# A change to a kernel

A Trainium2 kernel in Tile for eight cores. Each change is traced through the code before it is run; then its result is given, and at the end why.

## The inputs

From the reference program:

~~~python
kernel_name = 'mk_vit_tower_d1_tok_img256_r4_5d82d7'
~~~

The reference program's inputs, by name, type and shape, before any split over the cores:

~~~text
x: bfloat16 [64, 64, 64, 3]
L0_tok_fc0_w: bfloat16 [3, 32]
L0_tok_fc0_b: bfloat16 [32]
L0_tok_sw0: bfloat16 [32, 32, 20, 20]
L0_tok_cw0: bfloat16 [32, 32]
L0_tok_cb0: bfloat16 [32]
L0_tok_sw1: bfloat16 [32, 32, 20, 20]
L0_tok_cw1: bfloat16 [32, 32]
L0_tok_cb1: bfloat16 [32]
L0_tok_sw2: bfloat16 [32, 32, 20, 20]
L0_tok_cw2: bfloat16 [32, 32]
L0_tok_cb2: bfloat16 [32]
L0_tok_sw3: bfloat16 [32, 32, 20, 20]
L0_tok_cw3: bfloat16 [32, 32]
L0_tok_cb3: bfloat16 [32]
L0_tok_fc1_w: bfloat16 [32, 64]
L0_tok_fc1_b: bfloat16 [64]
L0_tok_fc2_w: bfloat16 [64, 1]
L0_tok_fc2_b: bfloat16 [1]
L0_attn_W_Q: bfloat16 [64, 64]
L0_attn_W_K: bfloat16 [64, 64]
L0_attn_W_V: bfloat16 [64, 64]
L0_ffn_gate_w: bfloat16 [64, 64]
L0_ffn_lattice_weights: bfloat16 [64, 64, 64]
L0_ffn_out_w: bfloat16 [64, 64]
L0_ffn_out_b: bfloat16 [64]
L0_ffn_ln_g: bfloat16 [64]
L0_ffn_ln_b: bfloat16 [64]
~~~

## The kernel

This version passes the check below.

~~~python
import numpy as np
import concourse.bass as bass
from concourse import mybir
DT = mybir.dt
F16, F32, BF16 = DT.float16, DT.float32, DT.bfloat16
ACTF = mybir.ActivationFunctionType
OP = mybir.AluOpType
AX = mybir.AxisListType
RS = 16.0
def input_shard_spec():
    return {"x": (("core_a", "core_b", "hbm"), None, None, None)}
def _constants():
    g5, q4 = np.arange(5), np.arange(4)
    hh, w32 = np.arange(64), np.arange(32)
    sgn = lambda s, t: -1.0 if (s and t) else 1.0
    kx_gq = (q4[None, :] * 5 + g5[:, None]).reshape(-1)
    th = 2 * np.pi * np.outer(hh, kx_gq) / 64
    e_h = np.stack([np.cos(th), -np.sin(th)], 1) / 8
    a1 = np.zeros((2, 64, 2, 2, 20))
    for t in range(2):
        for s in range(2):
            a1[t, :, s] = sgn(s, t) * e_h
    a1 = a1.reshape(128, 80)
    ky_sk = np.array([[2 * k + s for k in range(10)] for s in range(2)])
    def e_w(ph):
        return np.stack([np.stack([np.cos(ph), -np.sin(ph)], -1), np.stack([np.sin(ph), np.cos(ph)], -1)], -2) / 8
    a2 = np.zeros((32, 4, 2, 2, 10, 4, 2))
    for s in range(2):
        e = e_w(2 * np.pi * np.outer(w32, ky_sk[s]) / 64)
        for b in range(4):
            a2[:, b, s, :, :, b, :] = e.transpose(0, 2, 1, 3)
    a2 = a2.reshape(128, 320)
    a2x = a2.reshape(32, 4, 320).reshape(4, 8, 4, 320).transpose(0, 2, 1, 3).reshape(128, 320)
    dm = np.zeros((2, 10, 2, 2, 2, 2, 2, 32))
    for s in range(2):
        for k in range(10):
            ky = ky_sk[s, k]
            c = (1.0 if ky == 0 else 2.0) / 8
            ph = 2 * np.pi * ky * w32 / 64
            for b in range(2):
                dm[s, k, b, 0, b, s, 0] = c * np.cos(ph)
                dm[s, k, b, 0, b, s, 1] = c * np.sin(ph)
                dm[s, k, b, 1, b, s, 0] = -c * np.sin(ph)
                dm[s, k, b, 1, b, s, 1] = c * np.cos(ph)
    d_pad = np.zeros((128, 256))
    d_pad[:80] = dm.reshape(80, 256)
    gm = np.zeros((2, 2, 32, 2, 64))
    for s in range(2):
        for t in range(2):
            gm[s, 0, :20, t] = sgn(s, t) * np.cos(th).T / 8
            gm[s, 1, :20, t] = -sgn(s, t) * np.sin(th).T / 8
    gm = gm.reshape(128, 128)
    perm = np.zeros((128, 128))
    for b in range(4):
        for c in range(32):
            perm[b * 32 + c, c * 4 + b] = 1
    ident = np.eye(128)
    mbd = np.zeros((128, 4))
    for b in range(4):
        mbd[b * 32:b * 32 + 32, b] = 1
    m24 = np.zeros((128, 2, 4))
    for r in range(24):
        m24[r, r // 12, r % 4] = 1
    m24 = m24.reshape(128, 8)
    mhf = np.zeros((128, 2))
    mhf[:64, 0] = 1
    mhf[64:, 1] = 1
    lm = np.zeros((128, 8, 4))
    for b in range(4):
        for w in range(8):
            lm[b * 24 + w * 3:b * 24 + w * 3 + 3, w, b] = 1
    lm = lm.reshape(128, 32)
    parts = dict(a1=a1, m24=m24, ident=ident, a2x=a2x, mbd=mbd, mhf=mhf, lm=lm, d=d_pad, a2=a2, g=gm, perm=perm)
    off, o = {}, 0
    for k, v in parts.items():
        off[k] = (o, o + v.shape[1])
        o += v.shape[1]
    pack = np.concatenate(list(parts.values()), 1).astype(np.float16)
    D = 64
    inv = 1.0 / 10000.0 ** (np.arange(0, D, 2) / D)
    pos = np.arange(64)
    ang = pos[:, None] * inv[None]
    base = (np.arange(0, D, 2) + 0.4 * D) / (1.4 * D)
    sc = base[None] ** (pos[:, None] / 512.0)
    rep = lambda a: np.repeat(a, 2, axis=1).T
    tabs = []
    for f in (np.cos, np.sin):
        for scale in (sc, 1.0 / sc):
            tabs.append(rep(f(ang) * scale) * RS)
    rope = np.stack(tabs, 1)
    rope = np.concatenate([rope, rope], 0).reshape(128, 256)
    df = pos[None, :] - pos[:, None]
    dec = np.where(df >= 0, 0.96875 ** np.maximum(df, 0), 0.0)
    dt128 = np.zeros((128, 128))
    dt128[:64, :64] = dec
    dt128[64:, 64:] = dec
    tail = np.concatenate([rope, dt128], 1).astype(np.float32)
    return pack, off, tail
def kernel(tc, ins, outs):
    _body(tc, ins, outs)
def _body(tc, ins, outs, dbg=None):
    nc = tc.nc
    I = {k.replace("L0_tok_", "").replace("L0_attn_", "").replace("L0_ffn_", ""): v for k, v in ins.items()}
    pack_np, off, tail_np = _constants()
    NP = pack_np.shape[1]
    pack_d = nc.inline_tensor(pack_np, name="kc_pack")
    tail_d = nc.inline_tensor(tail_np, name="kc_tail")
    from contextlib import ExitStack
    es = ExitStack()
    with es:
        cp = es.enter_context(tc.sbuf_pool(name="const", bufs=1))
        wk = es.enter_context(tc.sbuf_pool(name="work", bufs=2))
        pw = es.enter_context(tc.psum_pool(name="pw", bufs=2))
        pz = es.enter_context(tc.psum_pool(name="pz", bufs=2))
        def ps(shape, dtype=F32, g=0):
            return pw.tile(shape, dtype, name="w%d" % g, tag="w%d" % g)
        pack = cp.tile([128, NP], F16, name="pack")
        C = lambda n, r=128: pack[:r, off[n][0]:off[n][1]]
        NA, NB = off["a2x"][1], off["d"][1]
        act0 = cp.tile([128, 1], F32, name="act0")
        nc.vector.memset(act0[:], 0.0)
        nc.scalar.activation(act0[:], act0[:], ACTF.Gelu)
        xn = cp.tile([128, 2, 4, 96], BF16, name="xn")
        for gm in range(2):
            for t in range(2):
                (nc.sync if t == 0 else nc.scalar).dma_start(
                    out=xn[64 * t:64 * t + 64, gm],
                    in_=I["x"].rearrange("(b g) h w c -> g h b (w c)", g=2)[gm, :, :, 96 * t:96 * t + 96])
        nc.sync.dma_start(out=pack[:, :NA], in_=pack_d[:, :NA])
        raws = []
        def load_raw(l, engs):
            raw = wk.tile([128, 32, 100], BF16, name="raw", tag="raw")
            raws.append(raw)
            for q in range(4):
                engs[q].dma_start(
                    out=raw[32 * q:32 * q + 32], in_=I["sw%d" % l][:, :, 5 * q:5 * q + 5, :].rearrange("i o g k -> i o (g k)"))
        rep_ap = lambda ap, n: ap.unsqueeze(0).to_broadcast([n] + list(ap.shape))
        col = lambda n: I[n].rearrange("(c o) -> c o", o=1)
        load_raw(0, [nc.sync, nc.sync, nc.gpsimd, nc.gpsimd])
        f0r = cp.tile([24, 32], BF16, name="f0r")
        for r in range(2):
            nc.scalar.dma_start(out=f0r[12 * r:12 * r + 12], in_=I["fc0_w"][:, :].unsqueeze(1).to_broadcast([3, 4, 32]))
        nc.scalar.dma_start(out=pack[:, NA:NB], in_=pack_d[:, NA:NB])
        f0T = cp.tile([32, 3], BF16, name="f0T")
        nc.scalar.dma_start(out=f0T[:], in_=I["fc0_w"].rearrange("a c -> c a"), allow_slow_non_contiguous=True)
        cwr = cp.tile([128, 4, 32], BF16, name="cwr")
        cbr = cp.tile([128, 4], BF16, name="cbr")
        c0b = cp.tile([128, 1], BF16, name="c0b")
        for l in range(4):
            nc.scalar.dma_start(out=cwr[:, l, :], in_=rep_ap(I["cw%d" % l][:, :], 4))
        nc.sync.dma_start(out=c0b[:], in_=rep_ap(col("fc0_b"), 4))
        for l in range(4):
            nc.sync.dma_start(out=cbr[:, l:l + 1], in_=rep_ap(col("cb%d" % l), 4))
        nc.sync.dma_start(out=pack[:, NB:], in_=pack_d[:, NB:])
        load_raw(1, [nc.sync] * 4)
        fc1r = cp.tile([128, 64], BF16, name="fc1r")
        nc.sync.dma_start(out=fc1r[:], in_=rep_ap(I["fc1_w"][:, :], 4))
        f1b = cp.tile([128, 1], BF16, name="f1b")
        nc.sync.dma_start(out=f1b[:], in_=rep_ap(col("fc1_b"), 2))
        f2r = cp.tile([128, 1], BF16, name="f2r")
        nc.sync.dma_start(out=f2r[:], in_=rep_ap(I["fc2_w"][:, :], 2))
        f2b = cp.tile([128, 1], BF16, name="f2b")
        nc.sync.dma_start(out=f2b[:], in_=col("fc2_b").to_broadcast([128, 1]))
        tailc = cp.tile([128, 384], F32, name="tailc")
        nc.sync.dma_start(out=tailc[:], in_=tail_d[:, :])
        rope = tailc[:, :256].rearrange("p (f k s) -> p f k s", f=2, k=2)
        decay = tailc[:, 256:384]
        wmoe = cp.tile([128, 32, 64], BF16, name="wmoe")
        nc.sync.dma_start(out=wmoe[:], in_=I["lattice_weights"].rearrange("(p e) d f -> (e d) p f", e=2))
        wr = cp.tile([128, 3, 64], BF16, name="wr")
        for j, n in enumerate(("W_Q", "W_K", "W_V")):
            nc.sync.dma_start(out=wr[:, j], in_=rep_ap(I[n][:, :], 2))
        gw = cp.tile([64, 2, 2, 64], BF16, name="gw")
        for j, n in enumerate(("gate_w", "out_w")):
            nc.sync.dma_start(out=gw[:, j], in_=I[n][:, :].unsqueeze(1).to_broadcast([64, 2, 64]))
        vecs = cp.tile([128, 3, 64], BF16, name="vecs")
        for j, n in enumerate(("out_b", "ln_g", "ln_b")):
            nc.sync.dma_start(out=vecs[:, j], in_=I[n].rearrange("(o c) -> o c", o=1).to_broadcast([128, 64]))
        wbds = [cp.tile([128, 100, 128], BF16, name="wbd%d" % i) for i in range(2)]
        nc.vector.memset(wbds[0][:, :65], 0.0)
        nc.gpsimd.memset(wbds[0][:, 65:], 0.0)
        U = [cp.tile([128, 64, 32, 2], F16, name="U%d" % g) for g in range(2)]
        for g in range(2):
            nc.gpsimd.memset(U[g][:, :, 20:32, :], 0.0)
        nc.gpsimd.memset(wbds[1][:], 0.0)
        def w0_part(eng, q, m0, m1):
            sl = slice(32 * q, 32 * q + 32)
            o, i_ = wbds[0][sl, m0:m1, 32 * q:32 * q + 32], raws[0][sl].rearrange("p o m -> p m o")[:, m0:m1]
            if eng is nc.scalar:
                eng.copy(o, i_)
            else:
                eng.tensor_copy(o, i_)
        def build_w(l):
            raw, wb = raws[l], wbds[l % 2]
            for q in range(4):
                sl = slice(32 * q, 32 * q + 32)
                nc.gpsimd.tensor_copy(wb[sl, :, 32 * q:32 * q + 32], raw[sl].rearrange("p o m -> p m o"))
        with tc.manual_schedule(engines={mybir.EngineType.DVE}):
            xo = cp.tile([128, 2, 4, 4, 24], BF16, name="xo")
            for gm in range(2):
                for hb in range(2):
                    nc.vector.tensor_copy(xo[:, gm, :, 2 * hb:2 * hb + 2],
                                          xn[:, gm].rearrange("p (b h) (j x) -> p h j b x", h=2, j=4)[:, hb])
            xof = xo[:].rearrange("p g j b x -> p g (j b x)")
            pt = ps([128, 2, 3, 80])
            for gm in range(2):
                for ch in range(3):
                    nc.tensor.matmul(pt[:, gm, ch], xof[:, gm].rearrange("p (m c) -> p c m", c=3)[:, ch], C("a1"), start=True, stop=True)
            f0bd = cp.tile([24, 2, 4, 32], BF16, name="f0bd")
            nc.vector.tensor_tensor(f0bd[:].rearrange("p g q c -> p (g q) c"), f0r[:].unsqueeze(1).to_broadcast([24, 8, 32]),
                                    C("m24", 24).unsqueeze(2).to_broadcast([24, 8, 32]), op=OP.mult)
            S10 = cp.tile([128, 2, 2, 5, 2, 3, 4], F16, name="S10")
            for gm in range(2):
                nc.vector.tensor_copy(S10[:, :, :, :, gm].rearrange("p s r g c q -> p c (s r g) q"),
                                      pt[:, gm].rearrange("p c (m q) -> p c m q", q=4))
            w0_part(nc.vector, 3, 0, 50)
            A2x = C("a2x").rearrange("p (s r n) -> p s r n", s=2, r=2)
            S3 = cp.tile([24, 5, 160], F16, name="S3")
            for (g0, g1) in ((0, 3), (3, 5)):
                pt = ps([24, g1 - g0, 2, 80], g=1)
                for g in range(g0, g1):
                    for sp in range(2):
                        for r in range(2):
                            nc.tensor.matmul(pt[:, g - g0, sp], S10[:, sp, r, g].rearrange("p m c q -> p (m c q)"), A2x[:, sp, r],
                                             start=(r == 0), stop=(r == 1))
                nc.vector.tensor_copy(S3[:, g0:g1].rearrange("p g n -> p (g n)"), pt[:].rearrange("p g s n -> p (g s n)"))
            S2 = cp.tile([128, 100, 2, 8], F16, name="S2", tag="S2")
            S2L = {0: S2}
            def fwd0(gm):
                for (g0, g1) in ((0, 3), (3, 5)):
                    pt = ps([128, g1 - g0, 160], g=gm)
                    nc.tensor.matmul(pt[:].rearrange("p g n -> p (g n)"), f0bd[:, gm].rearrange("p q c -> p (q c)"),
                                     S3[:, g0:g1].rearrange("p g n -> p (g n)"), start=True, stop=True)
                    nc.vector.tensor_copy(S2[:, 20 * g0:20 * g1, gm], pt[:].rearrange("p g (m x) -> p (g m) x", x=8))
            fwd0(0)
            w0_part(nc.vector, 0, 0, 100)
            w0_part(nc.vector, 1, 0, 50)
            fwd0(1)
            w0_part(nc.scalar, 2, 0, 100)
            w0_part(nc.scalar, 3, 50, 100)
            w0_part(nc.scalar, 1, 50, 100)
            identb = cp.tile([128, 128], BF16, name="identb")
            nc.vector.tensor_copy(identb[:], C("ident"))
            cwT = cp.tile([128, 4, 32], BF16, name="cwT")
            nc.vector.transpose(cwT[:].rearrange("p l o -> p (l o)"), cwr[:].rearrange("p l o -> p (l o)"))
            cwbd = cp.tile([128, 4, 4, 32], BF16, name="cwbd")
            for l in range(4):
                nc.vector.tensor_tensor(cwbd[:, l], cwT[:, l].unsqueeze(1).to_broadcast([128, 4, 32]),
                                        C("mbd").unsqueeze(2).to_broadcast([128, 4, 32]), op=OP.mult)
            f0rep = cp.tile([32, 32, 3], BF16, name="f0rep")
            nc.vector.tensor_copy(f0rep[:], f0T[:].unsqueeze(1).to_broadcast([32, 32, 3]))
            pt = ps([96, 32])
            nc.tensor.matmul(pt[:], f0rep[:].rearrange("p a b -> p (a b)"), cwT[:32, 0, :], start=True, stop=True)
            wc0 = cp.tile([96, 32], F16, name="wc0")
            nc.vector.tensor_copy(wc0[:], pt[:])
            L0 = wk.tile([96, 8, 4, 32], F16, name="L0", tag="y")
            nc.vector.tensor_tensor(L0[:].rearrange("p w b o -> p (w b) o"), wc0[:].unsqueeze(1).to_broadcast([96, 32, 32]),
                                    C("lm", 96).unsqueeze(2).to_broadcast([96, 32, 32]), op=OP.mult)
            XT = wk.tile([96, 2, 4, 128], BF16, name="XT", tag="y")
            pt = ps([96, 2, 4, 128], BF16, g=1)
            for gm in range(2):
                for j in range(4):
                    nc.tensor.transpose(pt[:, gm, j], xof[:, gm, 96 * j:96 * j + 96], identb[:])
            nc.vector.tensor_copy(XT[:], pt[:])
        def late_setup():
            fb = cp.tile([128, 2, 64], BF16, name="fc1bd")
            for h in range(2):
                sl = slice(64 * h, 64 * h + 64)
                nc.gpsimd.tensor_tensor(fb[sl], fc1r[sl].unsqueeze(1).to_broadcast([64, 2, 64]),
                                        C("mbd")[sl, 2 * h:2 * h + 2].unsqueeze(2).to_broadcast([64, 2, 64]), op=OP.mult)
            f2 = cp.tile([128, 2], BF16, name="fc2bd")
            nc.gpsimd.tensor_tensor(f2[:], f2r[:].to_broadcast([128, 2]), C("mhf"), op=OP.mult)
            w5 = cp.tile([128, 5, 2, 64], BF16, name="wqk")
            for j in range(3):
                nc.gpsimd.tensor_tensor(w5[:, 2 * j], wr[:, j].unsqueeze(1).to_broadcast([128, 2, 64]),
                                        C("mhf").unsqueeze(2).to_broadcast([128, 2, 64]), op=OP.mult)
            for j in (0, 2):
                src = w5[:, j].rearrange("p h (k two) -> p (h k) two", two=2)
                dst = w5[:, j + 1].rearrange("p h (k two) -> p (h k) two", two=2)
                nc.gpsimd.tensor_scalar(dst[:, :, 0], src[:, :, 1], -1.0, None, op0=OP.mult)
                nc.gpsimd.tensor_copy(dst[:, :, 1], src[:, :, 0])
            gwT = cp.tile([128, 2, 64], BF16, name="gwT")
            pt = ps([128, 2, 64], BF16)
            for j in range(2):
                nc.tensor.transpose(pt[:, j], gw[:, j].rearrange("p r d -> p (r d)"), identb[:64, :64])
            nc.vector.tensor_copy(gwT[:], pt[:])
            return fb[:].rearrange("p h f -> p (h f)"), f2, w5[:].rearrange("p j h f -> p j (h f)"), gwT
        Bs = cp.tile([128, 5], F32, name="Bs")
        cs = cp.tile([128, 6], F32, name="cs")
        c16h = cp.tile([128, 6], F16, name="c16h")
        w00 = cp.tile([32, 4, 4, 32], BF16, name="w00")
        def bias_layer(l):
            rhs = c0b[:] if l == 0 else c16h[:, l:l + 1]
            pt = ps([128, 1])
            nc.gpsimd.tensor_copy(w00[:, l], raws[l][:32, :, 0].unsqueeze(1).to_broadcast([32, 4, 32]))
            nc.tensor.matmul(pt[:], cwbd[:, l].rearrange("p b o -> p (b o)"), rhs, start=True, stop=False)
            nc.tensor.matmul(pt[:], w00[:, l].rearrange("p b o -> p (b o)"), rhs[:32], start=False, stop=True)
            nc.vector.tensor_tensor(Bs[:, l:l + 1], pt[:], cbr[:, l:l + 1], op=OP.add)
            nc.scalar.activation(cs[:, l + 1:l + 2], Bs[:, l:l + 1], ACTF.Gelu)
            nc.vector.tensor_copy(c16h[:, l + 1:l + 2], cs[:, l + 1:l + 2])
        dC = [cp.tile([128, 32, 128], F16, name="dC%d" % g) for g in range(2)]
        Uf = [u[:].rearrange("p m k t -> p m (k t)").bitcast(F32) for u in U]
        A2 = C("a2").rearrange("p (s r n) -> p s r n", s=2, r=2)
        Dm = C("d", 80).rearrange("p (b n) -> p b n", b=2)
        def warm(dst, n):
            nc.tensor.matmul(dst, C("ident"), C("a2")[:, :n], start=True, stop=True, skip_group_check=True)
        def fwd(l, gm):
            d = dC[gm]
            xP = wk.tile([128, 32, 32, 4], F16, name="xP", tag="xP")
            for j in range(4):
                pt = ps([128, 8, 32, 4], F16, g=gm)
                for w in range(8):
                    nc.tensor.transpose(pt[:, w].rearrange("p c b -> p (c b)"), d[:, 8 * j + w], C("perm"))
                nc.vector.tensor_copy(xP[:, :, 8 * j:8 * j + 8, :], pt[:].rearrange("p w c b -> p c w b"))
                yield 0.7
            S1 = wk.tile([128, 2, 2, 20, 32], F16, name="S1", tag="S1")
            S1v = S1[:].rearrange("p s r k c -> p c (s r k)")
            for c0 in range(0, 32, 6):
                n = min(6, 32 - c0)
                pt = ps([128, 6, 80], g=gm)
                for _ in range(1):
                    warm(pt[:, :4].rearrange("p c k -> p (c k)"), 320)
                for c in range(n):
                    nc.tensor.matmul(pt[:, c], xP[:, c0 + c].rearrange("p w b -> p (w b)"), C("a1"), start=True, stop=True)
                if (c0 // 6) % 2 == 1:
                    nc.scalar.copy(S1v[:, c0:c0 + n], pt[:, :n])
                else:
                    nc.vector.tensor_copy(S1v[:, c0:c0 + n], pt[:, :n])
                yield 0.45
            if l not in S2L:
                S2L[l] = cp.tile([128, 100, 2, 8], F16, name="S2", tag="S2")
            for (g0, g1) in ((0, 3), (3, 5)):
                pt = ps([128, g1 - g0, 2, 80], g=gm)
                for g in range(g0, g1):
                    for s in range(2):
                        for r in range(2):
                            nc.tensor.matmul(pt[:, g - g0, s], S1[:, s, r, 4 * g:4 * g + 4].rearrange("p q c -> p (q c)"), A2[:, s, r],
                                             start=(r == 0), stop=(r == 1))
                (nc.scalar.copy if g0 == 0 else nc.vector.tensor_copy)(
                    S2L[l][:, 20 * g0:20 * g1, gm], pt[:].rearrange("p g s (k x) -> p (g s k) x", x=8))
                yield 0.5
        def spectral(l):
            wb, S2 = wbds[l % 2], S2L[l]
            Mx = cp.tile([128, 5, 4, 80], F16, name="Mx", tag="Mx")
            for g in range(5):
                pt = ps([128, 320], g=g % 2)
                for _ in range(0):
                    warm(pt[:], 320)
                for s in range(2):
                    for k in range(10):
                        m = s * 10 + k
                        nc.tensor.matmul(pt[:, 16 * m:16 * m + 16], wb[:, g * 20 + 2 * k + s], S2[:, g * 20 + m].rearrange("p g x -> p (g x)"),
                                         start=True, stop=True)
                (nc.scalar.copy if g % 2 == 0 else nc.vector.tensor_copy)(
                    Mx[:, g].rearrange("p c (m x) -> p c m x", x=4), pt[:].rearrange("p (m c x) -> p c m x", c=4, x=4))
            return Mx
        def inverse(gm, Mx):
            TM = wk.tile([80, 2, 5, 128], F16, name="TM", tag="TM")
            for bp in range(2):
                pt = ps([80, 5, 128], F16, g=gm)
                for g in range(5):
                    nc.tensor.transpose(pt[:, g], Mx[:, g, 2 * gm + bp], C("ident"))
                nc.vector.tensor_copy(TM[:, bp], pt[:])
                yield 0.5
            Z = wk.tile([128, 32, 128], F16, name="Z", tag="Z")
            Zf = Z[:].bitcast(F32)
            for b in range(4):
                for h in range(2):
                    pt = ps([128, 10, 32], g=gm)
                    nc.tensor.matmul(pt[:].rearrange("p k o -> p (k o)"), Dm[:, b % 2],
                                     TM[:, b // 2].rearrange("p g m -> p (g m)")[:, 320 * h:320 * h + 320], start=True, stop=True)
                    nc.scalar.copy(U[gm][:, 16 * b:16 * b + 16, 10 * h:10 * h + 10, :].rearrange("p o k t -> p k o t"),
                                   pt[:].rearrange("p k (o t) -> p k o t", t=2))
                nc.vector.transpose(Zf[:, :, 16 * b:16 * b + 16].rearrange("p w m -> p m w"), Uf[gm][:, 16 * b:16 * b + 16])
                yield 0.8
            return Z
        def back(l, gm, Z):
            d = dC[gm]
            for j in range(4):
                pt = pz.tile([128, 2, 4, 128], F32, name="z", tag="z")
                for k in range(2):
                    bank = pt[:, k]
                    w0 = j * 8 + k * 4
                    if l == 0:
                        for w in range(4):
                            nc.tensor.matmul(bank[:, w], L0[:, k * 4 + w].rearrange("p b o -> p (b o)"), XT[:, gm, j],
                                             start=(w == 0), stop=False, skip_group_check=True)
                    else:
                        nc.tensor.matmul(bank.rearrange("p w m -> p (w m)"), cwbd[:, l].rearrange("p b o -> p (b o)"),
                                         d[:, w0:w0 + 4].rearrange("p w m -> p (w m)"), start=True, stop=False, skip_group_check=True)
                for k in range(2):
                    for w in range(4):
                        nc.tensor.matmul(pt[:, k, w], Z[:, j * 8 + k * 4 + w], C("g"), start=False, stop=True, skip_group_check=True)
                x32 = wk.tile([128, 1024], F32, name="x32", tag="x32")
                nc.scalar.activation(x32[:], pt[:].rearrange("p a w m -> p (a w m)"), ACTF.Gelu, bias=Bs[:, l:l + 1])
                o = d[:, 8 * j:8 * j + 8].rearrange("p w m -> p (w m)")
                nc.vector.tensor_scalar(o, x32[:], cs[:, l + 1:l + 2], None, op0=OP.subtract)
                yield 1.4
        def head_bias():
            fc1bd, fc2bd, _, _ = late["w"]
            pt = ps([128, 1])
            nc.tensor.matmul(pt[:], fc1bd[:64], c16h[:64, 4:5], start=True, stop=True)
            nc.vector.tensor_tensor(Bs[:, 4:5], pt[:], f1b[:], op=OP.add)
            nc.scalar.activation(cs[:, 5:6], Bs[:, 4:5], ACTF.Gelu)
            nc.vector.tensor_copy(c16h[:, 5:6], cs[:, 5:6])
            pt = ps([128, 1])
            nc.tensor.matmul(pt[:], c16h[:64, 5:6].to_broadcast([64, 128]), fc2bd[:64, 0:1], start=True, stop=True)
            cst = cp.tile([128, 1], F32, name="cst")
            nc.vector.tensor_tensor(cst[:], pt[:], f2b[:], op=OP.add)
            lnbc = cp.tile([128, 64], F32, name="lnbc")
            nc.gpsimd.tensor_scalar(lnbc[:], vecs[:, 2], cst[:], None, op0=OP.add)
            return lnbc
        small = es.enter_context(tc.sbuf_pool(name="small", bufs=2))
        mhalf = cp.tile([128, 2], F32, name="mhalf")
        nc.gpsimd.memset(mhalf[:], -0.5)
        def head(gm):
            fc1bd, fc2bd, _, _ = late["w"]
            d = dC[gm]
            ph = [ps([128, 64], g=gm) for _ in range(2)]
            def fc1(n):
                pt = pz.tile([128, 2, 4, 128], F32, name="z", tag="z")
                for b in range(2):
                    for hb in range(2):
                        nc.tensor.matmul(pt[64 * b:64 * b + 64, hb].rearrange("p w m -> p (w m)"), fc1bd[64 * hb:64 * hb + 64, 64 * b:64 * b + 64],
                                         d[64 * hb:64 * hb + 64, 4 * n:4 * n + 4].rearrange("p w m -> p (w m)"),
                                         start=True, stop=True, skip_group_check=True)
                return pt
            def act(pt):
                x32 = wk.tile([128, 1024], F32, name="x32", tag="x32")
                nc.scalar.activation(x32[:], pt[:].rearrange("p a w m -> p (a w m)"), ACTF.Gelu, bias=Bs[:, 4:5])
                return x32
            pts = [fc1(0), fc1(1)]
            x32 = act(pts[0])
            yield 1.1
            for n in range(8):
                cur = x32
                if n + 1 < 8:
                    x32 = act(pts[n + 1])
                y = wk.tile([128, 2, 4, 2, 64], F16, name="y", tag="y")
                nc.vector.tensor_scalar(y[:].rearrange("p b w t h -> p (b w t h)"), cur[:], cs[:, 5:6], None, op0=OP.subtract)
                if n + 2 < 8:
                    pts.append(fc1(n + 2))
                yield 0.75
                for w in range(4):
                    for t in range(2):
                        for b in range(2):
                            for hb in range(2):
                                nc.tensor.matmul(ph[b][64 * hb:64 * hb + 64, t * 32 + 4 * n + w:t * 32 + 4 * n + w + 1],
                                                 y[64 * b:64 * b + 64, hb, w, t], fc2bd[64 * b:64 * b + 64, b:b + 1],
                                                 start=True, stop=True, skip_group_check=True)
                yield 0.4
            return ph
        def stats(k, src):
            mv = small.tile([128, 2, 2], F32, name="mv", tag="mv%d" % k)
            ve = small.tile([128, 2], F32, name="ve", tag="ve%d" % k)
            sts = [small.tile([128, 6], F32, name="st%d" % b, tag="st%d_%d" % (k, b)) for b in range(2)]
            for b in range(2):
                nc.vector.bn_stats(sts[b][:], src[b])
            for b in range(2):
                nc.vector.bn_aggr(mv[:, b], sts[b][:])
            nc.vector.tensor_scalar(ve[:], mv[:, :, 1], 1e-5, None, op0=OP.add)
            return mv, ve
        def rstd(k, ve):
            rs = small.tile([128, 2], F32, name="rs", tag="rs%d" % k)
            nc.gpsimd.tensor_tensor(rs[:], ve[:], mhalf[:], op=OP.pow)
            return rs
        def tail(gm, ph, lnbc, res):
            _, _, wqk, gwT = late["w"]
            mv, ve = stats(0, [ph[0][:], ph[1][:]])
            rs = rstd(0, ve)
            Hd = small.tile([128, 2, 64], F32, name="Hd", tag="Hd")
            for b in range(2):
                nc.vector.tensor_copy(Hd[:, b], ph[b][:])
            yield 1.9
            hn = small.tile([128, 2, 64], F16, name="hn", tag="hn")
            for b in range(2):
                nc.vector.tensor_scalar(hn[:, b], Hd[:, b], mv[:, b, 0:1], rs[:, b:b + 1], op0=OP.subtract, op1=OP.mult)
            yield 0.5
            pt = ps([128, 128], F16, g=gm)
            nc.tensor.transpose(pt[:], hn[:].rearrange("p b d -> p (b d)"), C("ident"))
            yield 0.3
            hT = small.tile([128, 128], F16, name="hT", tag="hT")
            nc.vector.tensor_copy(hT[:], pt[:])
            yield 0.3
            pq = ps([128, 4, 128], g=gm)
            for j in range(4):
                nc.tensor.matmul(pq[:, j], wqk[:, j], hT[:], start=True, stop=True)
            pv = ps([128, 128], g=gm)
            nc.tensor.matmul(pv[:], hT[:], wqk[:, 4], start=True, stop=True)
            yield 0.6
            V = small.tile([128, 128], F16, name="V", tag="V")
            nc.scalar.copy(V[:], pv[:])
            ta = small.tile([128, 2, 2, 64], F32, name="ta", tag="ta")
            tb = small.tile([128, 2, 2, 64], F32, name="tb", tag="tb")
            pq4 = pq[:].rearrange("p (k two) (h s) -> p k two h s", two=2, h=2)
            for f, t in ((0, ta), (1, tb)):
                nc.vector.tensor_tensor(t[:], pq4[:, :, f], rope[:, f].unsqueeze(2).to_broadcast([128, 2, 2, 64]), op=OP.mult)
            yield 0.8
            QK = small.tile([128, 2, 128], F16, name="QK", tag="QK")
            nc.vector.tensor_tensor(QK[:].rearrange("p k (h s) -> p k h s", h=2), ta[:], tb[:], op=OP.add)
            yield 0.45
            pr = [ps([128, 128], g=gm) for _ in range(2)]
            for b in range(2):
                nc.tensor.matmul(pr[b][:], QK[64 * b:64 * b + 64, 1], QK[64 * b:64 * b + 64, 0], start=True, stop=True)
            yield 0.35
            R = small.tile([128, 2, 128], F16, name="R", tag="R")
            for b in range(2):
                nc.vector.tensor_tensor(R[:, b], pr[b][:], decay, op=OP.mult)
            yield 0.45
            po = ps([128, 2, 64], g=gm)
            for b in range(2):
                nc.tensor.matmul(po[:, b], R[:, b], V[:, 64 * b:64 * b + 64], start=True, stop=True)
            yield 0.3
            h1 = small.tile([128, 2, 64], F32, name="h1", tag="h1")
            nc.vector.scalar_tensor_tensor(h1[:], po[:], 1.0 / (RS * RS), Hd[:], op0=OP.mult, op1=OP.add)
            mv, ve = stats(1, [h1[:, 0], h1[:, 1]])
            rs = rstd(1, ve)
            yield 1.9
            xh = small.tile([128, 2, 64], F16, name="xh", tag="xh")
            for b in range(2):
                nc.vector.tensor_scalar(xh[:, b], h1[:, b], mv[:, b, 0:1], rs[:, b:b + 1], op0=OP.subtract, op1=OP.mult)
            xx = small.tile([128, 2, 64], F32, name="xx", tag="xx")
            mv1, rs1 = mv, rs
            yield 0.5
            pt = ps([128, 2, 128], F16, g=gm)
            for b in range(2):
                for r in range(2):
                    nc.tensor.transpose(pt[64 * r:64 * r + 64, b], xh[:, b], C("ident"))
            yield 0.4
            xT = small.tile([128, 2, 128], F16, name="xT", tag="xT")
            nc.vector.tensor_copy(xT[:], pt[:])
            xZ = small.tile([128, 2, 2, 64], F16, name="xZ", tag="xZ")
            nc.scalar.copy(xZ[:].rearrange("p i b t -> p b i t"), pt[:].rearrange("p b (i t) -> p b i t", i=2))
            yield 0.35
            pl = ps([128, 2, 64], g=gm)
            for b in range(2):
                nc.tensor.matmul(pl[:, b], xT[:64, b], gwT[:64, 0], start=True, stop=True)
            yield 0.35
            m8 = small.tile([128, 2, 8], F32, name="m8", tag="m8")
            nm = small.tile([128, 2], F32, name="nm", tag="nm")
            ex = small.tile([128, 2, 64], F32, name="ex", tag="ex")
            se = small.tile([128, 2, 64], F32, name="se", tag="se")
            sm = small.tile([128, 2], F32, name="sm", tag="sm")
            S = small.tile([128, 2, 64], F16, name="S", tag="S")
            for b in range(2):
                nc.vector.max(m8[:, b], pl[:, b])
            nc.vector.tensor_scalar(nm[:], m8[:, :, 0], -1.0, None, op0=OP.mult)
            for b in range(2):
                nc.scalar.activation(ex[:, b], pl[:, b], ACTF.Exp, bias=nm[:, b:b + 1])
            yield 1.1
            for b in range(2):
                nc.vector.scalar_tensor_tensor(se[:, b], pl[:, b], m8[:, b, 5:6], ex[:, b], op0=OP.is_ge, op1=OP.mult,
                                               accum_out=sm[:, b:b + 1])
            rc = small.tile([128, 2], F32, name="rc", tag="rc")
            nc.vector.reciprocal(rc[:], sm[:])
            for b in range(2):
                nc.vector.tensor_scalar(S[:, b], se[:, b], rc[:, b:b + 1], None, op0=OP.mult)
            yield 1.0
            lo = [ps([128, 256], g=gm) for _ in range(2)]
            def gates(pb, ch, q0):
                for q in range(q0, q0 + 4):
                    for b in range(2):
                        for i in range(2):
                            for e in range(2):
                                nc.tensor.transpose(pb[64 * e:64 * e + 64, i, q, b],
                                                    S[64 * i:64 * i + 64, b, 16 * ch + 2 * q + e:16 * ch + 2 * q + e + 1].to_broadcast([64, 64]),
                                                    C("ident")[64 * i:64 * i + 64, 64 * i:64 * i + 64])
            def gtile():
                return pz.tile([128, 2, 8, 2, 64], F16, name="z", tag="z")
            def mult(pb, Zm, i):
                nc.vector.tensor_tensor(Zm[:, i], pb[:, i].rearrange("p q b t -> p q (b t)"),
                                        xZ[:, i].rearrange("p b t -> p (b t)").unsqueeze(1).to_broadcast([128, 8, 128]), op=OP.mult)
            def experts(Zm, ch, q0):
                for q in range(q0, q0 + 4):
                    pp = ch * 8 + q
                    for e in range(2):
                        nc.tensor.matmul(lo[e][64 * (q % 2):64 * (q % 2) + 64], wmoe[64 * e:64 * e + 64, pp], Zm[64 * e:64 * e + 64, :, q],
                                         start=(pp < 2), stop=(pp >= 30), skip_group_check=True)
            pool_work = [
                lambda: nc.gpsimd.tensor_scalar(xx[:, 0], h1[:, 0], mv1[:, 0, 0:1], rs1[:, 0:1], op0=OP.subtract, op1=OP.mult),
                lambda: nc.gpsimd.tensor_scalar(xx[:, 1], h1[:, 1], mv1[:, 1, 0:1], rs1[:, 1:2], op0=OP.subtract, op1=OP.mult),
                lambda: nc.gpsimd.tensor_tensor(xx[:], xx[:], vecs[:, 0].unsqueeze(1).to_broadcast([128, 2, 64]), op=OP.add),
                lambda: nc.gpsimd.tensor_tensor(h1[:], h1[:], lnbc[:].unsqueeze(1).to_broadcast([128, 2, 64]), op=OP.add)]
            pbs = [gtile(), gtile()]
            for ch in range(2):
                for q0 in (0, 4):
                    gates(pbs[ch], ch, q0)
                    yield 0.43
            Zs = []
            for ch in range(5):
                if ch < 4:
                    Zs.append(wk.tile([128, 2, 8, 128], F16, name="Zm", tag="S1"))
                    mult(pbs[ch], Zs[ch], 0)
                if ch > 0:
                    if 1 <= ch <= 2:
                        pbs.append(gtile())
                        gates(pbs[ch + 1], ch + 1, 0)
                        yield 0.4
                        gates(pbs[ch + 1], ch + 1, 4)
                    pool_work.pop(0)()
                    experts(Zs[ch - 1], ch - 1, 0)
                    yield 0.4
                if ch < 4:
                    mult(pbs[ch], Zs[ch], 1)
                if ch > 0:
                    experts(Zs[ch - 1], ch - 1, 4)
                yield 0.6
            lo16 = [small.tile([128, 2, 2, 64], F16, name="lo%d" % e, tag="lo%d" % e) for e in range(2)]
            for e in range(2):
                (nc.scalar.copy, nc.vector.tensor_copy)[e](lo16[e][:].rearrange("p b i t -> p i b t"),
                                                           lo[e][:].rearrange("p (i b t) -> p i b t", b=2, i=2))
            yield 0.55
            pp_ = ps([128, 2, 64], g=gm)
            for b in range(2):
                for e in range(2):
                    nc.tensor.matmul(pp_[:, b], lo16[e][:, b].rearrange("p i t -> p (i t)"), gwT[:, 1], start=(e == 0), stop=(e == 1))
            yield 0.35
            hh = small.tile([128, 2, 64], F32, name="hh", tag="hh")
            nc.vector.tensor_tensor(hh[:], pp_[:], xx[:], op=OP.add)
            mv, ve = stats(2, [hh[:, 0], hh[:, 1]])
            rs = rstd(2, ve)
            hl = small.tile([128, 2, 64], F32, name="hl", tag="hl")
            for b in range(2):
                nc.vector.scalar_tensor_tensor(hl[:, b], hh[:, b], mv[:, b, 0:1], vecs[:, 1], op0=OP.subtract, op1=OP.mult)
            yield 1.9
            for b in range(2):
                nc.vector.scalar_tensor_tensor(res[:, b], hl[:, b], rs[:, b:b + 1], h1[:, b], op0=OP.mult, op1=OP.add)
        bias_layer(0)
        mine = cp.tile([128, 2, 2, 64], BF16, name="mine")
        late = {}
        def group(gm):
            for l in range(4):
                if l > 0:
                    yield from fwd(l, gm)
                Mx = yield "spectral"
                Z = yield from inverse(gm, Mx)
                yield from back(l, gm, Z)
                if dbg and gm == 0:
                    dbg("d_%d" % l, dC[0][:])
                if gm == 0 and l == 1:
                    late["w"] = late_setup()
            if gm == 0:
                late["cst"] = head_bias()
            yield "head"
            ph = yield from head(gm)
            yield from tail(gm, ph, late["cst"], mine[:, gm])
        every = wk.tile([128, 2, 8, 128], BF16, name="every", tag="Z")
        ov = outs[0].rearrange("(n x g) h d -> g x h n d", x=2, g=2)
        def joint(l):
            Mx = spectral(l)
            if l == 0:
                build_w(1)
            if l + 2 < 4:
                load_raw(l + 2, [nc.sync] * 4)
                build_w(l + 2)
            if l + 1 < 4:
                bias_layer(l + 1)
            return Mx
        gens = [[0.0, gm, group(gm), None] for gm in range(2)]
        parked, layer = [], 0
        with tc.collective(replica_groups=[list(range(8))], shared_outs=[every[:]], sems=2) as cc, ExitStack() as manual:
            while gens:
                gens.sort(key=lambda g: g[:2])
                g = gens[0]
                gm = g[1]
                try:
                    step = g[2].send(g[3])
                    g[3] = None
                    if step == "spectral":
                        parked.append(gens.pop(0))
                        if len(parked) == 2:
                            Mx = joint(layer)
                            layer += 1
                            t = max(p[0] for p in parked)
                            for p in parked:
                                p[0], p[3] = t + 7 * p[1], Mx
                            gens, parked = parked, []
                        continue
                    if step == "head":
                        if gm == 1:
                            manual.enter_context(tc.manual_schedule(engines=set((mybir.EngineType.PE, mybir.EngineType.DVE, mybir.EngineType.Activation, mybir.EngineType.Pool))))
                    else:
                        g[0] += step
                except StopIteration:
                    gens.pop(0)
                    cc.remote_dma_broadcast_einops(every[:, gm], mine[:, gm].rearrange("p b d -> p (b d)"), remote_sem=cc.sems[gm],
                                                   repeat="R p f -> S p R f")
                    cc.wait_inc(cc.sems[gm], 16, acquire=[every[:, gm]])
                    for hb in range(2):
                        (nc.scalar if hb == 1 and gm == 1 else nc.sync).dma_start(
                            out=ov[gm, hb], in_=every[64 * hb:64 * hb + 64, gm].rearrange("p r (b d) -> p (r b) d", b=2))
~~~

## The check

Each version is built for the chip and then run in the instruction-level simulator with its race detector on. The run must end, and the outputs must be finite and agree with the reference within bounds. A version can fail by a data race, a semaphore race, a deadlock, NaN or inf, wrong values, a read of memory that it has not written, or a refusal by the build. The simulator fills memory that was never written with NaN and refuses most reads of bytes that still belong to an earlier tile. Tile gives a tile its slot at its first write; tiles of one tag take their slots in the order in which the code first writes them, while other ready work may be reordered; a deadlock over slots is found when the kernel is built.

## Change 1, to the kernel above

~~~diff
--- before.py
+++ after.py
@@ -673,7 +673,7 @@
                             layer += 1
                             t = max(p[0] for p in parked)
                             for p in parked:
-                                p[0], p[3] = t + 7 * p[1], Mx
+                                p[0], p[3] = t + 1 * p[1], Mx
                             gens, parked = parked, []
                         continue
                     if step == "head":
~~~

### Trace

1. The diff has one hunk, in the driver loop: `p[0], p[3] = t + 7 * p[1], Mx` becomes `t + 1 * p[1]`. It alters the virtual start time of group 1 after each `joint`, hence the code order in which steps of the two generators are emitted. No shape, index or semaphore changes. Tags shared by both groups are touched through order: `z` (pool `pz`, 2 slots of 4 KiB, two banks each) and, in `wk`, `xP`, `S1`, `TM`, `Z`, `x32`, `y` (2 slots each). Tags `w0` and `w1` are per group.

2. Layers 0 to 3. Could the closer order alter data? `S2`, `Mx` and `wbd` are still handed over in `joint`, entered only when both generators are parked. Each group keeps its own `dC` and `U`. Outside the manual block ready work may be reordered, and the dependencies are tracked. No failure is seen here.

3. After the last `joint`, group 0 resumes at t and group 1 at t+1. Both spend 4.2 in `inverse` and 5.6 in `back`. With head start of group 0 as time 0, group 1 yields `"head"` at 1.0. There `manual.enter_context(tc.manual_schedule(engines=...PE, DVE, Activation, Pool))` fixes the order of those engines to code order for the rest.

4. Heads. `z` receives a0, a1, b0, b1, a2 and so on. Does b1 jam? It needs a1 or b0 free, and `act(pts[1])` of group 0 frees a1 at 1.1. That ACT write needs an `x32` slot, freed by the `y` write of a0, first in the DVE order and dependent only on `act(a0)` and work from before the heads. A middle trip, n=3, finds one live `z` tile per group at its start, and `act` precedes the next `fc1`. The last trip, n=7, writes no `z` tile. This place closes.

5. Tail times. A head costs 1.1 + 8 × 1.15 = 10.3. The yields from tail start to the first `gates` sum to 11.55. Group 0 therefore begins gates at 21.85, group 1 at 22.85. With the old factor group 1 began at 28.85, when group 0 had already read all its gate tiles and issued its last experts, so `z` and `S1` did not interleave there.

6. `small` tags: each is used once per group, with 2 slots, so the closer tails fit. The `lo` tiles use `w0` or `w1` and are private. These close.

7. Code order of gates, with a and b for the groups: a0 at 21.85 and 22.28; a1 first half 22.71; b0 first half 22.85; a1 second half 23.14; b0 second half 23.28. At 23.57 group 0 emits `mult(pbs[0], Zs[0], 0)` and the `i=1` half. Does b0 jam? Its slot comes from a0, whose two mults are next on DVE and need only earlier work. b0 proceeds.

8. Next on PE is the first half of b1 at 23.71. The two `z` slots then hold a1 and b0, so b1 waits for both mults of a1 or both mults of b0. Later PE work, including `experts(Zs[0], 0, 0)` of group 0 at 24.57 and its second half at 24.97, stands behind b1.

9. DVE order after the a0 mults: `mult(a1, 0)` at 24.17, which takes the second `S1` slot for Zm a1; then b's `mult(b0, 0)` at 22.85 + 1.72 = 24.57; and `mult(a1, 1)` only at 23.57 + 0.6 + 0.4 + 0.4 = 24.97.

10. Can `mult(b0, 0)` start? It is the first write of Zm b0, tag `S1`, whose two slots hold Zm a0 and Zm a1. Zm a0 is free only after `experts` of group 0's chunk 0, on PE behind b1. Zm a1 needs still later experts. Thus DVE waits for PE.

11. Can b1 start on PE? a1 lacks `mult(a1, 1)`, behind `mult(b0, 0)` on DVE; b0 lacks both of its mults. Thus PE waits for DVE. The cycle is PE gates b1 → `z` slot → DVE mults → `S1` slot → PE experts → gates b1. The margins, 23.71 against 24.57 and 24.57 against 24.97, are no ties.

12. The collective's semaphore waits are textually unchanged and come after this point. The slot cycle is fixed by two manual engine orders, so it is met on every schedule, and at build time before any value could be wrong. The forecast is a deadlock over slots.

Verdict before the run: it deadlocks (chance of passing: 5 in 100).

### Result

The version deadlocked.

~~~text
concourse.bass_interp.DeadlockException: Deadlock detected!
Tile Z_468 (needed by I-475, InstStreamTranspose from kernel.py::374) is waiting for a slot of tag 'Z' (without tag= or offset=, a tile's tag is its name) of pool 'work' (bufs=2); all of that tag's slots are held by Z_438, every_288.
Tile z_571 (needed by I-572, InstMatmult from kernel.py::386) is waiting for a slot of tag 'z' (without tag= or offset=, a tile's tag is its name) of pool 'pz' (bufs=2); all of that tag's slots are held by z_531, z_551.
If the tiles on a line above must be live at the same time, raise bufs= for their tag or give some of them another tag.
Core 0, ins I-540, InstMatmult from kernel.py::393 deadlocked waiting for instruction I-503, InstStreamTranspose from kernel.py::374 to complete in instruction I-540
Core 0, ins I-540, InstMatmult from kernel.py::393 deadlocked waiting for instruction I-489, InstStreamTranspose from kernel.py::374 to complete in instruction I-540
Core 0, ins I-541, InstMatmult from kernel.py::393 deadlocked waiting for instruction I-540, InstMatmult from kernel.py::393 to start in instruction I-541
Core 0, ins I-542, InstMatmult from kernel.py::393 deadlocked waiti
~~~

## Trying a fix

`Z_468`, group 1's layer-0 `Z`, needs a slot for its first transpose, I-475. `every_288` shares tag `Z`, so one slot remains for group 0's `Z_438`. With `t + 1 * p[1]`, group 1 writes `Z` at 2.0, while group 0's `back` runs from 4.2 to 8.4. Recounted numbers make `z_531` group 1's j=0, `z_551` group 0's j=1 and `z_571` group 1's j=1. I-540 waits for transposes I-489 and I-503, so group 1's `x32` is unwritten; group 0's next `x32` must follow it in tag order, hence `z_551` and `Z_438` stay held. The message is cut. `every` needs its own bytes: 4096 in `cp`, against 8192 in `wk`. Steps 8 to 11 name a second jam in the tails; a wait of 6.0 before group 1's head spaces those, while the closer layers stay.

~~~diff
--- before.py
+++ after.py
@@ -642,8 +642,10 @@
             if gm == 0:
                 late["cst"] = head_bias()
+            if gm == 1:
+                yield 6.0
             yield "head"
             ph = yield from head(gm)
             yield from tail(gm, ph, late["cst"], mine[:, gm])
-        every = wk.tile([128, 2, 8, 128], BF16, name="every", tag="Z")
+        every = cp.tile([128, 2, 8, 128], BF16, name="every")
         ov = outs[0].rearrange("(n x g) h d -> g x h n d", x=2, g=2)
         def joint(l):
~~~

Both `Z` slots now serve the two groups, and in code order every work tag has at most two live tiles during the layers. Group 1 reaches its head 7 after group 0, so gates, mults and experts follow the spacing that passed. The main risk is space: the printed shapes add up to about 211040 of about 212800 bytes per partition, about 1800 spare. A rounding tie near 12.7 may swap two steps that share no tag. Chance of passing: 87 in 100.

The patched version passed the check.

The run confirms that the build finds an order with `every` in `cp`, that the space suffices, and that the check passes; the patched version was not run on a chip. The patch cures the slot fault of the layers. It gives up the closer start for group 1's head and tail, where `yield 6.0` restores the spacing of 7. No run tested the move of `every` without that wait, so the jam of steps 8 to 11 is unproven.

## Why change 1 failed

The rule is that Tile keeps the first writes of one tag in code order, even where other ready work may move. It comes from how Tile gives slots, and a tile in `shared_outs=[every[:]]` counts against its tag like any other.

Before the change, `t + 7 * p[1]` put group 1's first `back` step at 11.2, after group 0's last at 8.4. Group 1's `Z` could wait for its slot while no `z` or `x32` tile of group 1 stood in front of group 0's.

On a chip. The build stops while the instructions are being ordered, so no program exists and nothing reaches a chip.

The trace in hindsight. The outcome was forecast, but by another cause: the trace's cycle runs through gates, `z` and `S1` after the last `joint`, while the build stopped on `Z` in layer 0. The deciding error is in step 2, which cleared the layers; steps 8 to 11 describe a later point that the build did not reach.

Step 1, "in `wk`, `xP`, `S1`, `TM`, `Z`, `x32`, `y` (2 slots each)": `every` holds one of the two for `Z`. The same step's "Tags `w0` and `w1` are per group" is too broad, though it did not decide the result: `spectral` uses both through `g=g % 2`, and `bias_layer`, `late_setup` and `head_bias` use `w0` by default. Step 2, "No failure is seen here": group 1's `back` starts at 5.2, before group 0's last reads at 8.4. Step 12, "it is met on every schedule": the build stopped earlier, and the patched version spaces the gates, so no run met that cycle. The times of steps 5, 8 and 9 recount correctly.

To carry over. When a change shifts the interleaving of two generators that share pool tags, list every tile under each tag, including one held by a collective's `shared_outs`, and replay the code order from the first layer on with the slots that remain.
